# A change to a kernel

A Trainium2 kernel in raw Bass. Each change is traced through the code before it is run; then its result is given, and at the end why.

## The inputs

From the reference program:

~~~python
kernel_name = 'mk_audio_tower_d1_tok_audfeat2048_r4_e97e9c'
~~~

The reference program's inputs, by name, type and shape:

~~~text
x: float32 [128, 375, 512]
L0_attn_Wq: float32 [512, 512]
L0_attn_Wk: float32 [128, 512]
L0_attn_Wv: float32 [128, 512]
L0_attn_Wo: float32 [512, 512]
L0_ffn_gate_w: float32 [512, 8]
L0_ffn_w1: float32 [8, 512, 448]
L0_ffn_w2: float32 [8, 448, 512]
L0_ffn_w3: float32 [8, 512, 448]
L0_ffn_sw1: float32 [512, 448]
L0_ffn_sw2: float32 [448, 512]
L0_ffn_sw3: float32 [512, 448]
L0_ffn_expert_bias: float32 [8]
~~~

## The kernel

This version passes the check below. Parts that the changes do not touch are left out, as marked.

~~~python
from contextlib import ExitStack
import concourse.bass as bass
from concourse import mybir
F32 = mybir.dt.float32
F32R = mybir.dt.float32r
BF16 = mybir.dt.bfloat16
I32 = mybir.dt.int32
U32 = mybir.dt.uint32
ALU = mybir.AluOpType
ACT = mybir.ActivationFunctionType
AX = mybir.AxisListType
P = 128
# ... lines 13 to 17 left out
    def __init__(self, sem, per=1, batches=None):
        self.sem, self.per, self.batches = sem, per, batches
    def at(self, batch, k=None):
        j, off = batch
        if self.batches and isinstance(j, int) and 2 * j + off >= self.batches:
            j, off, k = 0, self.batches - 1, None
        value = 2 * self.per * j + (self.per * off + (self.per if k is None else k))
        return max(value, 0) if isinstance(value, int) else value
class DmaSignal:
    def __init__(self, even, odd, per=1):
        self.sems, self.per = (even, odd), per
    def of(self, batch):
        return self.sems[batch[1] % 2]
    def at(self, batch):
        value = 16 * self.per * batch[0] + 16 * self.per * (batch[1] // 2 + 1)
        return max(value, 0) if isinstance(value, int) else value
def back(batch, k):
    return (batch[0], batch[1] - k)
def audio_tower(nc, x, wq, wk, wv, wo, gate_w, w1, w2, w3, sw1, sw2, sw3, expert_bias, cos, sin, out):
    NB, C3, D = x.shape
    C = C3 // 3
    E, _, HID = w1.shape
    HD = 64
    NH = wq.shape[0] // HD
    NKV = wk.shape[0] // HD
    G = NH // NKV
    QKV = (NH + 2 * NKV) * HD
    QK = (NH + NKV) * HD
    KC = D // P
    HC = 4
    HW = HID // HC
    HG = HID + E
# ... lines 50 to 57 left out
    VW = HD + 1
# ... lines 59 to 62 left out
    with ExitStack() as ctx:
# ... lines 64 to 71 left out
        ps = ctx.enter_context(nc.psum_tensor("ps", [P, 8, 512], F32))
# ... lines 73 to 77 left out
        wqkv = resident("wqkv", [P, KC, QKV])
        woT = resident("woT", [P, KC, D])
        w1g = resident("w1g", [P, KC, HG])
        w3s = resident("w3s", [P, KC, HID])
        w2s = resident("w2s", [P, HC, D])
        TAIL = HID - 3 * P
# ... lines 84 to 95 left out
        vaug = sbuf("vaug", [P, NKV, VW], F32, tower)
        vT = [sbuf(f"vT_{part}", [P, KC, C], F32R, tower) for part in ("high", "low")]
        with ExitStack() as c0:
            s_raw, s_const, s_const2, s_pe, s_hi, s_lo, s_set, s_empty = (
                c0.enter_context(nc.semaphore(n)) for n in
# ... lines 101 to 116 left out
            with nc.Block() as block:
# ... lines 118 to 157 left out
                def _(dve):
# ... lines 159 to 162 left out
                    nc.vector.memset(vaug[:, :, HD:VW], 1.0).then_inc(s_set, 1)
                    dve.wait_ge(s_const2, 2)
                    nc.vector.tensor_copy(tri[:], trif[:]).then_inc(s_set, 1)
                    for n, (_, w, col) in enumerate(jobs):
                        dve.wait_ge(s_hi, n + 1)
                        nc.vector.tensor_tensor(w[1][:, :, col:col + P],
                                                ps[:, n % 2, :].rearrange("p (k m) -> p k m", k=KC),
                                                w[0][:, :, col:col + P].bitcast(F32), ALU.subtract).then_inc(s_lo, 1)
                    for n, (raw, w) in enumerate(direct):
                        dve.wait_ge(s_hi, len(jobs) + n + 1)
                        if n < 2:
                            nc.vector.tensor_tensor(w[1][:], raw[:], w[0][:].bitcast(F32), ALU.subtract).then_inc(s_lo, 1)
# ... lines 175 to 177 left out
                    nc.vector.tensor_tensor(w2s[1][0:TAIL, 3, :], raw_2[0:TAIL, 3, :],
                                            w2s[0][0:TAIL, 3, :].bitcast(F32), ALU.subtract).then_inc(s_lo, 1)
                @block.tensor
                def _(pe):
                    pe.wait_ge(s_raw, 16 * N_LOADS)
                    pe.wait_ge(s_const2, 2)
                    for n, (src, _, _) in enumerate(jobs):
                        if n >= 2:
                            pe.wait_ge(s_lo, n - 1)
                        for k in range(KC):
                            last = nc.tensor.transpose(ps[:, n % 2, k * P:(k + 1) * P], src[:, k * P:(k + 1) * P],
                                                       ident[:])
                        last.then_inc(s_pe, 1)
                @block.scalar
                def _(act):
                    for n, (_, w, col) in enumerate(jobs):
                        act.wait_ge(s_pe, n + 1)
                        nc.scalar.activation(w[0][:, :, col:col + P],
                                             ps[:, n % 2, :].rearrange("p (k m) -> p k m", k=KC),
                                             ACT.Copy).then_inc(s_hi, 1)
                    act.wait_ge(s_raw, 16 * N_LOADS)
                    for raw, w in direct:
                        nc.scalar.activation(w[0][:], raw[:], ACT.Copy).then_inc(s_hi, 1)
# ... lines 201 to 214 left out
        st2, ag2 = one("st2", [P, 6]), one("ag2", [P, 2])
        ve1, rs1 = one("ve1", [P, 1]), one("rs1", [P, 1])
        ve2, rs2 = one("ve2", [P, 1]), one("rs2", [P, 1])
        xn = one("xn", [P, D])
        xT = parts("xT", [P, KC, P])
        rc = one("rc", [P, QK])
        rsn = one("rsn", [P, QK])
        qkT = parts("qkT", [P, NH // 2 + 1, C])
        prob = one("prob", [P, NKV, G * C])
        rden = one("rden", [P, NH])
        attn = one("attn", [P, NH, HD])
        aT = parts("aT", [P, KC, P])
        h2 = pair("h2", [P, D])
        y = pair("y", [P, D])
        yT = parts("yT", [P, KC, P])
# ... lines 230 to 232 left out
        hT = parts("hT", [P, HC, P])
        h3 = pair("h3", [P, D])
# ... lines 235 to 244 left out
        x_in, h3_out, y_out = (dma_signal(n) for n in ("x_in", "h3_out", "y_out"))
        scattered = dma_signal("scattered", 2)
        wo_ps, xT_ps, vT_ps, eT_ps = signal("wo_ps"), signal("xT_ps"), signal("vT_ps"), signal("eT_ps", KC)
        q_ps, yT_ps, kv_ps = signal("q_ps"), signal("yT_ps"), signal("kv_ps")
        up_ps, qk_ps, rT_ps, hT_ps = signal("up_ps", 2), signal("qk_ps", KC), signal("rT_ps"), signal("hT_ps")
        s_ps, o_ps, pv_ps, aT_ps = signal("s_ps", 2), signal("o_ps"), signal("pv_ps", 2), signal("aT_ps")
        rank_ps, dn_ps = signal("rank_ps"), signal("dn_ps")
        xT_hi, vT_hi, yT_hi, v_sb, th_sb = (signal(n) for n in ("xT_hi", "vT_hi", "yT_hi", "v_sb", "th_sb"))
        ex_sb, e_sb, qkT_hi, hT_hi = signal("ex_sb"), signal("e_sb", KC), signal("qkT_hi"), signal("hT_hi")
        tanh_sb, p_sb = signal("tanh_sb", 2), signal("p_sb", 2)
        aT_hi, qk_hi, e_hi, vT_sb = signal("aT_hi"), signal("qk_hi"), signal("e_hi", KC), signal("vT_sb")
        e_norm = signal("e_norm", KC)
        h_sb, st1_sb, ag1_sb, xn_sb = signal("h_sb"), signal("st1_sb"), signal("ag1_sb"), signal("xn_sb")
        h2_sb, st2_sb, ag2_sb, y_sb = signal("h2_sb"), signal("st2_sb"), signal("ag2_sb"), signal("y_sb")
        xT_lo, max_sb, yT_lo = signal("xT_lo"), signal("max_sb", KC), signal("yT_lo")
        rope_sb, nl_sb, ga_sb, gb_sb = signal("rope_sb", 3), signal("nl_sb"), signal("ga_sb"), signal("gb_sb")
        qkT_lo, hT_lo, pick, m16_sb = signal("qkT_lo"), signal("hT_lo"), signal("pick", 12), signal("m16_sb")
        rden_sb, attn_sb, rz_sb = signal("rden_sb", 2), signal("attn_sb", 2), signal("rz_sb")
        e_lo = signal("e_lo", KC)
        h3_sb, aT_lo, place = signal("h3_sb"), signal("aT_lo"), signal("place", 5)
        qk_lo, rope_add, vT_lo, x_scaled = signal("qk_lo"), signal("rope_add"), signal("vT_lo"), signal("x_scaled")
        ve1_sb, rs1_sb, ve2_sb, rs2_sb = signal("ve1_sb"), signal("rs1_sb"), signal("ve2_sb"), signal("rs2_sb")
        past = sem("past")
        def alone(eng):
            eng.sem_inc(past, 1)
        def product(pe, dst, lhs, rhs, rows, c0, c1, lo, at):
            for i, (a, b) in enumerate(PASSES):
                if i == 2:
                    pe.wait_ge(lo, at)
                for k in range(KC):
                    last = nc.tensor.matmul(dst, lhs[a][:rows, k, 0:C], rhs[b][:rows, k, c0:c1],
                                            start=(k == 0 and i == 0), stop=(k == KC - 1 and i == 2))
            return last
# ... lines 278 to 285 left out
            for n in range(NB - 2, NB + LAG):
                static(n)
        QS = 1.0 / float(C) ** 0.25
        RANKS = D - 2 * E
# ... lines 290 to 295 stand in the diff
                def rows_of(table, batch):
                    row0 = C * (2 * batch[0] + batch[1])
                    return table[row0:row0 + C, :] if isinstance(row0, int) else table[bass.ds(row0, C), :]
                def load(b):
                    sp.wait_ge(qk_lo.sem, qk_lo.at(back(b, 2)))
                    sp.wait_ge(vT_ps.sem, vT_ps.at(back(b, 2)))
                    alone(sp)
                    n = 2 * b[0] + b[1]
                    src = x[n] if isinstance(n, int) else x[bass.ds(n, 1)].rearrange("o c d -> (o c) d")
                    sp.dma_start(X[b[1] % 2][0:C, :, :],
                                 src.rearrange("(a c) d -> c a d", a=3)).then_inc(x_in.of(b), 16)
                def step(t, has, n):
# ... lines 308 to 312 left out
                    if has(2):
                        sp.wait_ge(y_sb.sem, y_sb.at(f))
                        alone(sp)
                        sp.dma_start(rows_of(normed, f), y[f[1] % 2][0:C, :]).then_inc(y_out.of(f), 16)
                    if has(3):
                        sp.wait_ge(h3_sb.sem, h3_sb.at(g))
                        alone(sp)
                        sp.dma_start(rows_of(out, g), h3[g[1] % 2][0:C, :]).then_inc(h3_out.of(g), 16)
                each_step(sp, step)
                for b in ((0, NB - 2), (0, NB - 1)):
                    sp.wait_ge(h3_out.of(b), h3_out.at(b))
                    sp.wait_ge(y_out.of(b), y_out.at(b))
            @block.tensor
            def _(pe):
                def turn(bank, src):
                    for k in range(KC):
                        last = nc.tensor.transpose(ps[:, bank, k * C:(k + 1) * C], src[0:C, k * P:(k + 1) * P],
                                                   ident[0:C, 0:C])
                    return last
                def step(t, has, n):
                    a, f, g = back(t, 1), back(t, 2), back(t, 3)
                    p, pf = t[1] % 2, f[1] % 2
                    def down_part(k, part, c=0, last=False):
                        return nc.tensor.matmul(ps[0:C, 6, :], hT[c][:, k, 0:C], w2s[part][:, k, 0:D],
                                                start=(k == 0 and part == 0 and c == 0), stop=last)
                    def scores(i):
                        if i == 0:
                            pe.wait_ge(qk_hi.sem, qk_hi.at(t))
                            pe.wait_ge(qk_lo.sem, qk_lo.at(t))
                            pe.wait_ge(e_lo.sem, e_lo.at(a))
# ... lines 343 to 347 left out
                        for n_, (b, c) in enumerate(PASSES):
                            last = nc.tensor.matmul(ps[:, (i + 1) % 2, :], qk[b][0:C, 0, i * P:(i + 1) * P],
                                                    qk[c][0:C, 1, :], start=(n_ == 0), stop=(n_ == 2))
                        last.then_inc(qk_ps.sem, 1)
                    def turn_weights(j):
                        if j == 0:
                            pe.wait_ge(e_norm.sem, e_norm.at(t))
                        elif j == 2:
                            pe.wait_ge(attn_sb.sem, attn_sb.at(f))
                        elif j == 3:
                            pe.wait_ge(e_lo.sem, e_lo.at(t, 2))
                        for i in range(KC):
                            last = nc.tensor.transpose(ps[:, E_BANK[j], i * P:(i + 1) * P], e[:, i, j * P:(j + 1) * P],
                                                       ident[:])
                        last.then_inc(eT_ps.sem, 1)
                    def blend(j, c, b):
                        return nc.tensor.matmul(ps[0:C, 0, :], vT[b][:, j, :], e_cut[c][:, j, :],
                                                start=(j == 0 and b == 0 and c == 0), stop=(j == KC - 1 and c == 1))
                    def attend(kv):
                        pe.wait_ge(p_sb.sem, p_sb.at(f, kv + 1))
                        for j in range(G):
                            last = nc.tensor.matmul(ps[0:C, 7 - kv, j * VW:(j + 1) * VW],
                                                    prob[0:C, kv, j * C:(j + 1) * C], vaug[0:C, kv, :],
                                                    start=True, stop=True)
                        last.then_inc(pv_ps.sem, 1)
                    if has(0):
# ... lines 374 to 380 stand in the diff
                        scores(3)
                    if has(0):
                        pe.wait_ge(x_in.of(t), x_in.at(t))
                        pe.wait_ge(qkT_lo.sem, qkT_lo.at(f))
                        for k in range(KC):
                            last = nc.tensor.transpose(ps[:, 2, k * C:(k + 1) * C],
                                                       X[p][0:C, 2, k * P:(k + 1) * P], ident[0:C, 0:C])
                        last.then_inc(vT_ps.sem, 1)
                    if has(1):
                        pe.wait_ge(xn_sb.sem, xn_sb.at(a))
                        pe.wait_ge(place.sem, place.at(back(g, 1)))
                        turn(3, xn).then_inc(xT_ps.sem, 1)
                    if has(2):
                        pe.wait_ge(v_sb.sem, v_sb.at(f))
                        pe.wait_ge(gb_sb.sem, gb_sb.at(g))
                        attend(0)
# ... lines 397 to 405 stand in the diff
                        for k in range(3):
                            nc.tensor.transpose(ps[:, 2, k * C:(k + 1) * C], gb[0:C, k * P:(k + 1) * P],
                                                ident[0:C, 0:C])
                        nc.tensor.transpose(ps[0:TAIL, 2, 3 * C:4 * C], gb[0:C, 3 * P:HID],
                                            ident[0:C, 0:C]).then_inc(hT_ps.sem, 1)
                    if has(2):
                        pe.wait_ge(attn_sb.sem, attn_sb.at(f))
                        pe.wait_ge(xT_lo.sem, xT_lo.at(a))
                        turn(3, attn[:, :, :].rearrange("p a b -> p (a b)")).then_inc(aT_ps.sem, 1)
                    if has(0):
# ... lines 416 to 428 stand in the diff
                            for k in range(3):
                                down_part(k, part)
                        pe.wait_ge(hT_lo.sem, hT_lo.at(g))
                        for part in range(2):
                            down_part(3, part)
                        for k in range(3):
                            last = down_part(k, 0, c=1, last=(k == 2))
                        last.then_inc(dn_ps.sem, 1)
                        pe.wait_ge(m16_sb.sem, m16_sb.at(g))
                        pe.wait_ge(aT_lo.sem, aT_lo.at(f))
                        nc.tensor.matmul(ps[0:C, 3, RANKS:RANKS + E], tri[0:C, 0:C], m16[0:C, :],
                                         start=True, stop=True)
# ... lines 441 to 447 stand in the diff
                        pe.wait_ge(hT_lo.sem, hT_lo.at(g))
                        if has(0):
                            pe.wait_ge(vT_sb.sem, vT_sb.at(t))
                        for k in range(NH // 2 + 1):
                            last = nc.tensor.transpose(ps[:, 2 + k // 4, (k % 4) * C:(k % 4 + 1) * C],
# ... lines 453 to 489 stand in the diff
                def hi_part(dst, bank):
                    return nc.scalar.activation(dst[0][:, :, 0:C], ps[:, bank, 0:KC * C].rearrange("p (k c) -> p k c", k=KC),
                                                ACT.Copy)
                def round_scores(b):
                    act.wait_ge(x_in.of(b), x_in.at(b))
                    act.wait_ge(qk_ps.sem, qk_ps.at(back(b, 2)))
                    nc.scalar.activation(X[b[1] % 2][0:C, 0:2, :], X[b[1] % 2][0:C, 0:2, :], ACT.Copy,
                                         scale=QS).then_inc(x_scaled.sem, 1)
                    act.wait_ge(x_scaled.sem, x_scaled.at(b))
                    nc.scalar.activation(qk_high[b[1] % 2][0:C, :, :], X[b[1] % 2][0:C, 0:2, :],
                                         ACT.Copy).then_inc(qk_hi.sem, 1)
                def step(t, has, n):
# ... lines 502 to 509 left out
                        nc.scalar.activation(e[:, i, :], ps[:, (i + 1) % 2, :], ACT.Exp,
                                             bias=negmax[:, i:i + 1],
                                             accum_out=total[:, i:i + 1]).then_inc(e_sb.sem, 1)
                    def weights_hi(j):
                        act.wait_ge(eT_ps.sem, eT_ps.at(t, j + 1))
# ... lines 515 to 525 stand in the diff
                        act.wait_ge(up_ps.sem, up_ps.at(g, 1))
                        act.wait_ge(ga_sb.sem, ga_sb.at(back(g, 1)))
                        nc.scalar.activation(th[0:C, :], ps[0:C, 6, 0:HID], ACT.Tanh, scale=0.5).then_inc(th_sb.sem, 1)
                        act.wait_ge(nl_sb.sem, nl_sb.at(g))
                        act.wait_ge(pick.sem, pick.at(back(g, 1)))
                        nc.scalar.activation(ex[0:C, :], ps[0:C, 6, HID:HG], ACT.Exp, bias=nl[0:C, :],
                                             accum_out=se[0:C, :]).then_inc(ex_sb.sem, 1)
# ... lines 533 to 538 stand in the diff
                        act.wait_ge(kv_ps.sem, kv_ps.at(f))
                        hi_part(xT, 3).then_inc(xT_hi.sem, 1)
                    if has(0):
                        weights(3)
                        act.wait_ge(vT_ps.sem, vT_ps.at(t))
                        act.wait_ge(vT_lo.sem, vT_lo.at(a))
                        nc.scalar.activation(vT_full[:, :, :], ps[:, 2, 0:KC * C].rearrange("p (k c) -> p k c", k=KC),
                                             ACT.Copy).then_inc(vT_sb.sem, 1)
                        act.wait_ge(rz_sb.sem, rz_sb.at(t))
                        for i in range(KC):
                            nc.scalar.activation(e[:, i, :], e[:, i, :], ACT.Copy,
                                                 scale=rz[:, i:i + 1]).then_inc(e_norm.sem, 1)
                    if has(2):
# ... lines 552 to 557 stand in the diff
                        nc.scalar.activation(hT[0][:, 0:3, 0:C], ps[:, 2, 0:3 * C].rearrange("p (k c) -> p k c", k=3),
                                             ACT.Copy)
# ... lines 560 to 573 stand in the diff
                    if has(-1):
# ... lines 575 to 598 stand in the diff
                def lo_part(dst, bank):
                    return nc.vector.tensor_tensor(dst[1][:, :, 0:C], ps[:, bank, 0:KC * C].rearrange(
                        "p (k c) -> p k c", k=KC), dst[0][:, :, 0:C].bitcast(F32), ALU.subtract)
                def step(t, has, n):
                    a, f, g = back(t, 1), back(t, 2), back(t, 3)
                    pa, pf, pg = a[1] % 2, f[1] % 2, g[1] % 2
# ... lines 605 to 610 left out
                    def weights_lo(j):
                        dve.wait_ge(e_hi.sem, e_hi.at(t, j + 1))
                        dve.wait_ge(o_ps.sem, o_ps.at(a))
                        nc.vector.tensor_tensor(e_cut[1][:, j, :], ps[:, E_BANK[j], :], e_cut[0][:, j, :].bitcast(F32),
                                                ALU.subtract).then_inc(e_lo.sem, 1)
                    def normalise(kv):
                        dve.wait_ge(pv_ps.sem, pv_ps.at(f, kv + 1))
                        av = ps[0:C, 7 - kv, 0:G * VW].rearrange("p (j d) -> p j d", j=G)
                        rd_v = rden[0:C, kv * G:(kv + 1) * G]
                        nc.vector.reciprocal(rd_v, av[:, :, HD]).then_inc(rden_sb.sem, 1)
                        dve.wait_ge(rden_sb.sem, rden_sb.at(f, kv + 1))
                        dve.wait_ge(aT_ps.sem, aT_ps.at(g))
                        nc.vector.tensor_tensor(attn[0:C, kv * G:(kv + 1) * G, :], av[:, :, 0:HD],
                                                rd_v[:, :, None].to_broadcast([C, G, HD]),
                                                ALU.mult).then_inc(attn_sb.sem, 1)
# ... lines 626 to 632 left out
                    if has(1):
# ... lines 634 to 636 left out
                        alone(dve)
                        nc.vector.bn_aggr(ag1[0:C, :], st1[0:C, :]).then_inc(ag1_sb.sem, 1)
                    if has(3):
                        dve.wait_ge(th_sb.sem, th_sb.at(g))
                        dve.wait_ge(pick.sem, pick.at(back(g, 1)))
                        nc.vector.tensor_reduce(nl[0:C, :], ps[0:C, 6, HID:HG], AX.X, ALU.max,
# ... lines 643 to 645 left out
                    if has(1):
                        dve.wait_ge(rs1_sb.sem, rs1_sb.at(a))
                        dve.wait_ge(xT_ps.sem, xT_ps.at(f))
                        nc.vector.tensor_scalar(xn[0:C, :], h[pa][0:C, :], ag1[0:C, 0:1], rs1[0:C, :],
                                                ALU.subtract, ALU.mult).then_inc(xn_sb.sem, 1)
                    if has(3):
                        dve.wait_ge(ex_sb.sem, ex_sb.at(g))
                        nc.vector.scalar_tensor_tensor(ga[0:C, :], th[0:C, :], 1.0, ps[0:C, 6, 0:HID],
                                                       ALU.add, ALU.mult).then_inc(ga_sb.sem, 1)
                        dve.wait_ge(ga_sb.sem, ga_sb.at(g))
                        dve.wait_ge(up_ps.sem, up_ps.at(g))
                        dve.wait_ge(hT_ps.sem, hT_ps.at(back(g, 1)))
                        nc.vector.scalar_tensor_tensor(gb[0:C, :], ga[0:C, :], 0.5, ps[0:C, 7, 0:HID],
                                                       ALU.mult, ALU.mult).then_inc(gb_sb.sem, 1)
                    if has(0):
                        maxima(1)
                    if has(3):
                        dve.wait_ge(place.sem, place.at(back(g, 1)))
                        chosen(nc.vector.reciprocal(rse[0:C, :], se[0:C, :]))
                        chosen(nc.vector.tensor_scalar(sc[0:C, :], ex[0:C, :], rse[0:C, :], None, ALU.mult))
                        chosen(nc.vector.tensor_tensor(met[0:C, :], sc[0:C, :], bias_t[0:C, :], ALU.add))
                        alone(dve)
                        chosen(nc.vector.max(v8[0:C, :], met[0:C, :]))
                    if has(1):
                        dve.wait_ge(xT_hi.sem, xT_hi.at(a))
                        lo_part(xT, 3).then_inc(xT_lo.sem, 1)
# ... lines 672 to 678 left out
                    if has(3):
                        alone(dve)
                        chosen(nc.vector.max_index(i8[0:C, :], v8[0:C, :], met[0:C, :]))
                        chosen(nc.vector.tensor_copy(i2[0:C, :], i8[0:C, 0:2]))
                        for k in range(2):
                            chosen(nc.vector.tensor_scalar(oh[0:C, k, :], iota8[0:C, :], i2[0:C, k:k + 1], None,
                                                           ALU.is_equal))
# ... lines 686 to 709 stand in the diff
                        nc.vector.tensor_tensor(rc[0:C, :].rearrange("p (h d) -> p h d", h=heads),
                                                flat.rearrange("p (h d) -> p h d", h=heads),
                                                cos_t[0:C, None, :].to_broadcast([C, heads, HD]),
                                                ALU.mult).then_inc(rope_sb.sem, 1)
                        turned = rsn[0:C, :].rearrange("p (h s d) -> p h s d", h=heads, s=2)
                        for s in range(2):
                            sines = sin_t[0:C, None, s * (HD // 2):(s + 1) * (HD // 2)]
                            nc.vector.tensor_tensor(turned[:, :, s, :], halves[:, :, 1 - s, :],
# ... lines 718 to 723 stand in the diff
                        dve.wait_ge(h2_sb.sem, h2_sb.at(f))
                        nc.vector.bn_stats(st2[0:C, :], h2[pf][0:C, :]).then_inc(st2_sb.sem, 1)
                        dve.wait_ge(st2_sb.sem, st2_sb.at(f))
# ... lines 727 to 750 stand in the diff
                            chosen(nc.vector.scalar_tensor_tensor(junk[0:C, :], sc[0:C, :], 1.0, oh[0:C, k, :],
                                                                  ALU.mult, ALU.mult, accum_out=entry[k][pg][0:C, 1:2]))
                        chosen(nc.vector.tensor_scalar(tokf[:], tokf[:], float(C), None, ALU.add))
                        for k in range(2):
# ... lines 755 to 762 stand in the diff
                        placed(nc.vector.tensor_tensor(base[:, :], ps[:, 3, RANKS + E:RANKS + 2 * E], base[:, :], ALU.add), 2)
                        for k in range(2):
                            placed(nc.vector.scalar_tensor_tensor(junk[0:C, :], posb[0:C, :], 1.0, oh[0:C, k, :],
                                                                  ALU.mult, ALU.mult, accum_out=slotf[0:C, k:k + 1]), 3 + k)
                        placed(nc.vector.tensor_copy(slot[pg][0:C, :], slotf[0:C, :]), 5)
                each_step(dve, step)
            @block.gpsimd
            def _(pool):
                last_entry = pool.to_reg(REGIONS - 1)
                def rstd(b, aggr, ve, rs, aggr_sb, ve_done, rs_done, rs_used):
                    pool.wait_ge(aggr_sb.sem, aggr_sb.at(b))
                    pool.wait_ge(rs_used.sem, rs_used.at(back(b, 1)))
                    alone(pool)
                    nc.gpsimd.tensor_scalar(ve[0:C, :], aggr[0:C, 1:2], EPS, None, ALU.add).then_inc(ve_done.sem, 1)
                    pool.wait_ge(ve_done.sem, ve_done.at(b))
                    alone(pool)
                    nc.gpsimd.tensor_tensor(out=rs[0:C, :], in0=ve[0:C, :], in1=mhalf[0:C, :],
                                            op=ALU.pow).then_inc(rs_done.sem, 1)
                def cut_scores(b):
# ... lines 782 to 784 left out
                    alone(pool)
                    nc.gpsimd.tensor_tensor(out=qk_low[0:C, :, :], in0=X[q][0:C, 0:2, :],
                                            in1=qk_high[q][0:C, :, :].bitcast(F32),
                                            op=ALU.subtract).then_inc(qk_lo.sem, 1)
                def step(t, has, n):
                    a, f, g = back(t, 1), back(t, 2), back(t, 3)
                    if n == 0:
# ... lines 792 to 797 stand in the diff
                        alone(pool)
# ... lines 799 to 810 stand in the diff
                        if has(2):
                            pool.wait_ge(y_sb.sem, y_sb.at(f))
                            alone(pool)
                        cut_scores(back(t, -1))
                    if has(3):
                        pool.wait_ge(pick.sem, pick.at(g))
                        pool.wait_ge(place.sem, place.at(g))
                        alone(pool)
                        for k in range(2):
                            nc.gpsimd.indirect_dma_start(
                                routed, bass.IndirectOffsetOnAxis(ap=slot[g[1] % 2][0:C, k:k + 1], axis=0),
                                entry[k][g[1] % 2][0:C, :], None, bounds_check=last_entry,
                                oob_is_err=False).then_inc(scattered.of(g), 16)
                each_step(pool, step)
                for b in ((0, NB - 2), (0, NB - 1)):
                    pool.wait_ge(scattered.of(b), scattered.at(b))
# ... lines 827 to 831 left out
        with ExitStack() as c1:
# ... lines 833 to 841 left out
            with nc.Block() as block:
# ... lines 843 to 849 left out
                def _(dve):
# ... lines 851 to 856 left out
                    then(nc.vector.tensor_tensor(groups[:], base[0:1, :], skip[:], ALU.subtract))
                    then(nc.vector.tensor_scalar(groups[:], groups[:], float(P - 1), None, ALU.add))
# ... lines 859 to 862 left out
                    then(nc.vector.tensor_scalar(groups[:], groups[:], float(GROUP_TILES - 1),
                                                 float((1 << THIRD) // GROUP_TILES + 1), ALU.add, ALU.mult))
# ... lines 865 to 882 left out
        with ExitStack() as c2:
# ... lines 884 to 886 left out
            FULL = 3
            TAIL = HID - FULL * P
# ... lines 889 to 912 left out
            rT_ps, u_ps, d_ps = tiles("t_rT_ps"), tiles("t_u_ps", 2), tiles("t_d_ps")
# ... lines 914 to 936 left out
            with nc.Block() as block:
                @block.sync
                def _(sp):
                    def at(table, group):
                        n = 2 * group[0] + group[1]
                        return table[0:1, n:n + 1] if isinstance(n, int) else table[0:1, bass.ds(n, 1)]
                    def fetch_entries(group):
# ... lines 944 to 951 left out
                        sp.dma_start(entries[group[1] % 2][:], routed[bass.ds(row, GROUP), :].rearrange(
                            "(p i) c -> p i c", p=P)).then_inc(entries_in.of(group), 16)
                    def fetch_weights(group):
# ... lines 955 to 957 left out
                        sp.dma_start(raws[0][:], w1[bass.ds(ex, 1)].rearrange(
                            "o (k p) h -> p (o k) h", p=P)).then_inc(w_in[0].of(group), 16)
# ... lines 960 to 962 left out
                        sp.dma_start(raws[1][:, :, 0:TAIL], third[:, :, FULL * P:HID]).then_inc(w_in[1].of(group), 16)
                        sp.dma_start(raws[1][:, :, TAIL:HID], third[:, :, 0:FULL * P]).then_inc(w_in[1].of(group), 16)
# ... lines 965 to 967 left out
                        sp.dma_start(raws[2][:, 0:FULL, :], second[:, 0:FULL * P, :].rearrange(
                            "o (k p) h -> p (o k) h", p=P)).then_inc(w_in[2].of(group), 16)
# ... lines 970 to 984 left out
                def _(pe):
                    def turn_rows(group, i):
# ... lines 987 to 989 left out
                        for k in range(KC):
                            last = nc.tensor.transpose(ps[:, i % 2, k * P:(k + 1) * P],
                                                       rows[i][:, k * P:(k + 1) * P], ident[:])
                        last.then_inc(rT_ps.sem, 1)
# ... lines 994 to 1049 left out
                def _(act):
                    def split_up(group, n):
                        act.wait_ge(w_in[n].of(group), w_in[n].at(group))
                        act.wait_ge(u_ps.sem, u_ps.at(block_of(back(group, 2), FULL)))
                        nc.scalar.activation(W13[group[1] % 2][0][:, :, n * HID:(n + 1) * HID], raws[n][:],
                                             ACT.Copy).then_inc(w_hi[n].sem, 1)
                    def split_down(group):
                        act.wait_ge(w_in[2].of(group), w_in[2].at(group))
                        act.wait_ge(d_ps.sem, d_ps.at(tile_of(back(group, 2), T - 1)))
                        nc.scalar.activation(W2[group[1] % 2][0][:], raws[2][:], ACT.Copy).then_inc(w_hi[2].sem, 1)
# ... lines 1060 to 1063 left out
                    def rows_hi(group, i):
                        act.wait_ge(rT_ps.sem, rT_ps.at(tile_of(group, i)))
                        nc.scalar.activation(rT[0][:, :, i * P:(i + 1) * P], ps[:, i % 2, :].rearrange(
                            "p (k c) -> p k c", k=KC), ACT.Copy).then_inc(rT_hi.sem, 1)
# ... lines 1068 to 1073 left out
                    def inner_hi(group, c, n=P):
                        act.wait_ge(gb_sb.sem, gb_sb.at(block_of(group, c)))
                        nc.scalar.activation(uT[0][0:n, c, :], gb[c % 2][0:n, :], ACT.Copy).then_inc(uT_hi.sem, 1)
                    def work(group, first, left):
# ... lines 1078 to 1102 left out
                        nc.scalar.activation(vb[0:TAIL, :], ps[TAIL:P, 4, 0:GROUP], ACT.Copy).then_inc(vb_sb.sem, 1)
# ... lines 1104 to 1271 left out
~~~

## The check

Each version is built for the chip and then run in the instruction-level simulator with its race detector on. The run must end, and the outputs must be finite and agree with the reference within bounds. A version can fail by a data race, a semaphore race, a deadlock, NaN or inf, wrong values, a read of memory that it has not written, or a refusal by the build. The simulator fills memory that was never written with NaN and refuses most reads of bytes that still belong to an earlier tile. The race detector takes semaphore waits and drains, with what follows from them, as order. Queue order serves between TensorE's matmuls and transposes, except in the row-tile case below; on another engine it does not order a compute instruction's write after an earlier compute instruction's read, whatever the distance. It also counts as data races, when nothing orders them, two engines on one PSUM bank and 32-partition quadrant, reads included; two matmuls from different row tiles of one tiling mode into one bank and quadrant; and two Pool instructions in which different Q7 cores both read or both write the same 16 partitions, the cores being counted from each operand's start partition. A wait on an engine's compute instruction covers its earlier compute instructions. Most reads of SBUF or PSUM bytes last written under another tensor's name are refused, padding included.

## Change 1, to the kernel above

~~~diff
--- before.py
+++ after.py
@@ -290,6 +290,7 @@
         CAPF = 50.0
         TANH = 1.0 / (16.0 * CAPF)
         E_BANK = (0, 1, 6, 1)
+        S_BANK = (5, 4)
         with nc.Block() as block:
             @block.sync
             def _(sp):
@@ -374,7 +375,7 @@
                         scores(0)
                         scores(1)
                     if has(3):
-                        pe.wait_ge(tanh_sb.sem, tanh_sb.at(f))
+                        pe.wait_ge(h2_sb.sem, h2_sb.at(g))
                         product(pe, ps[0:C, 7, 0:HID], yT, w3s, P, 0, HID, yT_lo.sem, yT_lo.at(g)).then_inc(up_ps.sem, 1)
                     if has(0):
                         scores(2)
@@ -397,9 +398,12 @@
                         pe.wait_ge(ga_sb.sem, ga_sb.at(g))
                         attend(1)
                     if has(1):
-                        pe.wait_ge(yT_lo.sem, yT_lo.at(g))
+                        pe.wait_ge(tanh_sb.sem, tanh_sb.at(f))
                         pe.wait_ge(xT_hi.sem, xT_hi.at(a))
                         product(pe, ps[0:C, 4, :], xT, wqkv, P, 0, D, xT_lo.sem, xT_lo.at(a)).then_inc(q_ps.sem, 1)
+                    if has(1):
+                        pe.wait_ge(tanh_sb.sem, tanh_sb.at(f))
+                        product(pe, ps[0:C, 5, 0:QKV - D], xT, wqkv, P, D, QKV, xT_lo.sem, xT_lo.at(a)).then_inc(kv_ps.sem, 1)
                     if has(3):
                         pe.wait_ge(gb_sb.sem, gb_sb.at(g))
                         pe.wait_ge(vT_sb.sem, vT_sb.at(t))
@@ -416,13 +420,11 @@
                         turn_weights(0)
                         turn_weights(1)
                         turn_weights(2)
-                    if has(1):
-                        pe.wait_ge(tanh_sb.sem, tanh_sb.at(f))
-                        product(pe, ps[0:C, 5, 0:QKV - D], xT, wqkv, P, D, QKV, xT_lo.sem, xT_lo.at(a)).then_inc(kv_ps.sem, 1)
                     if has(2):
                         pe.wait_ge(aT_hi.sem, aT_hi.at(f))
                         product(pe, ps[0:C, 7, :], aT, woT, P, 0, D, aT_lo.sem, aT_lo.at(f)).then_inc(wo_ps.sem, 1)
                     if has(3):
+                        pe.wait_ge(attn_sb.sem, attn_sb.at(f))
                         pe.wait_ge(e_lo.sem, e_lo.at(t, 3))
                         pe.wait_ge(hT_hi.sem, hT_hi.at(g))
                         for part in range(2):
@@ -441,7 +443,17 @@
                         nc.tensor.matmul(ps[:, 3, RANKS + E:RANKS + 2 * E], ones16[0:C, :], m16[0:C, :],
                                          start=True, stop=True).then_inc(rank_ps.sem, 1)
                     if has(0):
+                        pe.wait_ge(vT_lo.sem, vT_lo.at(t))
+                        pe.wait_ge(e_lo.sem, e_lo.at(t, 1))
+                        for j in range(3):
+                            pe.wait_ge(e_hi.sem, e_hi.at(t, j + 1))
+                            for b in range(2):
+                                blend(j, 0, b)
                         turn_weights(3)
+                    if has(2):
+                        pe.wait_ge(y_sb.sem, y_sb.at(f))
+                        pe.wait_ge(rope_sb.sem, rope_sb.at(a))
+                        turn(4, y[pf]).then_inc(yT_ps.sem, 1)
                     if has(1):
                         pe.wait_ge(rope_add.sem, rope_add.at(a))
                         pe.wait_ge(aT_lo.sem, aT_lo.at(f))
@@ -453,37 +465,32 @@
                                                        rc[0:C, k * P:(k + 1) * P], ident[0:C, 0:C])
                         last.then_inc(rT_ps.sem, 1)
                     if has(0):
-                        pe.wait_ge(vT_lo.sem, vT_lo.at(t))
-                        pe.wait_ge(e_lo.sem, e_lo.at(t, 1))
-                        for j in range(KC):
-                            pe.wait_ge(e_hi.sem, e_hi.at(t, j + 1))
-                            for b in range(2):
-                                blend(j, 0, b)
-                    if has(2):
-                        pe.wait_ge(y_sb.sem, y_sb.at(f))
-                        pe.wait_ge(rope_sb.sem, rope_sb.at(a))
-                        turn(4, y[pf]).then_inc(yT_ps.sem, 1)
+                        pe.wait_ge(e_lo.sem, e_lo.at(t, 3))
+                        for j in range(3):
+                            blend(j, 1, 0)
+                        pe.wait_ge(e_hi.sem, e_hi.at(t, KC))
+                        for b in range(2):
+                            blend(3, 0, b)
+                        for j in range(3, KC):
+                            pe.wait_ge(e_lo.sem, e_lo.at(t, j + 1))
+                            last = blend(j, 1, 0)
+                        last.then_inc(o_ps.sem, 1)
+                    if has(2):
+                        pe.wait_ge(yT_hi.sem, yT_hi.at(f))
+                        pe.wait_ge(h3_sb.sem, h3_sb.at(g))
+                        product(pe, ps[0:C, 6, 0:HG], yT, w1g, P, 0, HG, yT_lo.sem, yT_lo.at(f)).then_inc(up_ps.sem, 1)
                     if has(1):
                         pe.wait_ge(qkT_lo.sem, qkT_lo.at(a))
                         pe.wait_ge(v_sb.sem, v_sb.at(a))
                         pe.wait_ge(rope_sb.sem, rope_sb.at(a))
-                        pe.wait_ge(h2_sb.sem, h2_sb.at(f))
+                        pe.wait_ge(yT_lo.sem, yT_lo.at(f))
                         for kv in range(NKV):
                             r = slice(kv * HD, (kv + 1) * HD)
                             for i, (b, c) in enumerate(PASSES):
-                                last = nc.tensor.matmul(ps[0:C, 5 + 2 * kv, 0:G * C], qkT[b][r, NH // 2, :],
+                                last = nc.tensor.matmul(ps[0:C, S_BANK[kv], 0:G * C], qkT[b][r, NH // 2, :],
                                                         qkT[c][r, 0:G, :].rearrange("p a b -> p (a b)"),
                                                         start=(i == 0), stop=(i == 2))
                             last.then_inc(s_ps.sem, 1)
-                    if has(0):
-                        for j in range(KC):
-                            pe.wait_ge(e_lo.sem, e_lo.at(t, j + 1))
-                            last = blend(j, 1, 0)
-                        last.then_inc(o_ps.sem, 1)
-                    if has(2):
-                        pe.wait_ge(yT_hi.sem, yT_hi.at(f))
-                        pe.wait_ge(h3_sb.sem, h3_sb.at(g))
-                        product(pe, ps[0:C, 6, 0:HG], yT, w1g, P, 0, HG, yT_lo.sem, yT_lo.at(f)).then_inc(up_ps.sem, 1)
                 each_step(pe, step)
             @block.scalar
             def _(act):
@@ -515,11 +522,11 @@
                         act.wait_ge(o_ps.sem, o_ps.at(a))
                         nc.scalar.activation(e_cut[0][:, j, :], ps[:, E_BANK[j], :], ACT.Copy).then_inc(e_hi.sem, 1)
                     def soften(kv):
-                        act.wait_ge(s_ps.sem, s_ps.at(a, kv + 1))
-                        act.wait_ge(pv_ps.sem, pv_ps.at(f))
-                        nc.scalar.activation(prob[0:C, kv, :], ps[0:C, 5 + 2 * kv, 0:G * C], ACT.Tanh,
+                        act.wait_ge(s_ps.sem, s_ps.at(f, kv + 1))
+                        act.wait_ge(pv_ps.sem, pv_ps.at(g))
+                        nc.scalar.activation(prob[0:C, kv, :], ps[0:C, S_BANK[kv], 0:G * C], ACT.Tanh,
                                              scale=TANH).then_inc(tanh_sb.sem, 1)
-                        act.wait_ge(tanh_sb.sem, tanh_sb.at(a, kv + 1))
+                        act.wait_ge(tanh_sb.sem, tanh_sb.at(f, kv + 1))
                         nc.scalar.activation(prob[0:C, kv, :], prob[0:C, kv, :], ACT.Exp,
                                              scale=CAPF).then_inc(p_sb.sem, 1)
                     if has(3):
@@ -533,6 +540,10 @@
                     if has(0):
                         weights(0)
                         weights(1)
+                    if has(2):
+                        soften(0)
+                        soften(1)
+                    if has(0):
                         weights(2)
                     if has(1):
                         act.wait_ge(xT_ps.sem, xT_ps.at(a))
@@ -552,6 +563,10 @@
                         act.wait_ge(aT_ps.sem, aT_ps.at(f))
                         act.wait_ge(wo_ps.sem, wo_ps.at(g))
                         hi_part(aT, 3).then_inc(aT_hi.sem, 1)
+                    if has(0):
+                        weights_hi(0)
+                        weights_hi(1)
+                        weights_hi(2)
                     if has(3):
                         act.wait_ge(hT_ps.sem, hT_ps.at(g))
                         act.wait_ge(dn_ps.sem, dn_ps.at(back(g, 1)))
@@ -560,14 +575,11 @@
                         nc.scalar.activation(hT[0][0:TAIL, 3, 0:C], ps[0:TAIL, 2, 3 * C:4 * C],
                                              ACT.Copy).then_inc(hT_hi.sem, 1)
                     if has(1):
-                        act.wait_ge(kv_ps.sem, kv_ps.at(a))
+                        act.wait_ge(rope_sb.sem, rope_sb.at(a))
                         act.wait_ge(pv_ps.sem, pv_ps.at(f))
                         nc.scalar.activation(vaug[0:C, :, 0:HD], ps[0:C, 5, QK - D:QKV - D].rearrange(
                             "p (g d) -> p g d", g=NKV), ACT.Copy).then_inc(v_sb.sem, 1)
                     if has(0):
-                        weights_hi(0)
-                        weights_hi(1)
-                        weights_hi(2)
                         act.wait_ge(vT_sb.sem, vT_sb.at(t))
                         act.wait_ge(o_ps.sem, o_ps.at(a))
                         nc.scalar.activation(vT[0][:, :, :], vT_full[:, :, :], ACT.Copy).then_inc(vT_hi.sem, 1)
@@ -575,24 +587,20 @@
                         round_scores(back(t, -1))
                     if has(0):
                         weights_hi(3)
+                    if has(2):
+                        act.wait_ge(yT_ps.sem, yT_ps.at(f))
+                        act.wait_ge(up_ps.sem, up_ps.at(g))
+                        hi_part(yT, 4).then_inc(yT_hi.sem, 1)
                     if has(1):
                         act.wait_ge(rT_ps.sem, rT_ps.at(a))
                         act.wait_ge(s_ps.sem, s_ps.at(f))
                         nc.scalar.activation(qkT[0][:, 0:4, :], ps[:, 2, 0:4 * C].rearrange("p (k c) -> p k c", k=4),
                                              ACT.Copy)
                         nc.scalar.activation(qkT[0][:, 4, :], ps[:, 3, 0:C], ACT.Copy).then_inc(qkT_hi.sem, 1)
-                    if has(2):
-                        act.wait_ge(yT_ps.sem, yT_ps.at(f))
-                        act.wait_ge(up_ps.sem, up_ps.at(g))
-                        hi_part(yT, 4).then_inc(yT_hi.sem, 1)
-                    if has(1):
-                        soften(0)
                     if has(0):
                         act.wait_ge(o_ps.sem, o_ps.at(t))
                         act.wait_ge(h2_sb.sem, h2_sb.at(f))
                         nc.scalar.activation(h[p][0:C, :], ps[0:C, 0, :], ACT.Copy).then_inc(h_sb.sem, 1)
-                    if has(1):
-                        soften(1)
                 each_step(act, step)
             @block.vector
             def _(dve):
@@ -686,24 +694,9 @@
                         dve.wait_ge(rank_ps.sem, rank_ps.at(back(g, 1)))
                         nc.vector.tensor_tensor(m16[0:C, :], oh[0:C, 0, :], oh[0:C, 1, :],
                                                 ALU.add).then_inc(m16_sb.sem, 1)
-                    if has(2):
-                        dve.wait_ge(aT_hi.sem, aT_hi.at(f))
-                        lo_part(aT, 3).then_inc(aT_lo.sem, 1)
-                    if has(3):
-                        dve.wait_ge(hT_hi.sem, hT_hi.at(g))
-                        nc.vector.tensor_tensor(hT[1][:, 0:3, 0:C],
-                                                ps[:, 2, 0:3 * C].rearrange("p (k c) -> p k c", k=3),
-                                                hT[0][:, 0:3, 0:C].bitcast(F32), ALU.subtract)
-                        nc.vector.tensor_tensor(hT[0][TAIL:P, 3, 0:C], ps[0:TAIL, 2, 3 * C:4 * C],
-                                                hT[0][0:TAIL, 3, 0:C].bitcast(F32),
-                                                ALU.subtract).then_inc(hT_lo.sem, 1)
-                    if has(0):
-                        weights_lo(0)
-                        weights_lo(1)
-                        weights_lo(2)
                     if has(1):
                         dve.wait_ge(rT_ps.sem, rT_ps.at(f))
-                        dve.wait_ge(v_sb.sem, v_sb.at(a))
+                        dve.wait_ge(kv_ps.sem, kv_ps.at(a))
                         heads = QK // HD
                         flat = ps[0:C, 4:6, :].rearrange("p a b -> p (a b)")[:, 0:QK]
                         halves = flat.rearrange("p (h s d) -> p h s d", h=heads, s=2)
@@ -718,6 +711,21 @@
                                                     sines.to_broadcast([C, heads, HD // 2]),
                                                     ALU.mult).then_inc(rope_sb.sem, 1)
                     if has(2):
+                        dve.wait_ge(aT_hi.sem, aT_hi.at(f))
+                        lo_part(aT, 3).then_inc(aT_lo.sem, 1)
+                    if has(0):
+                        weights_lo(0)
+                        weights_lo(1)
+                        weights_lo(2)
+                    if has(3):
+                        dve.wait_ge(hT_hi.sem, hT_hi.at(g))
+                        nc.vector.tensor_tensor(hT[1][:, 0:3, 0:C],
+                                                ps[:, 2, 0:3 * C].rearrange("p (k c) -> p k c", k=3),
+                                                hT[0][:, 0:3, 0:C].bitcast(F32), ALU.subtract)
+                        nc.vector.tensor_tensor(hT[0][TAIL:P, 3, 0:C], ps[0:TAIL, 2, 3 * C:4 * C],
+                                                hT[0][0:TAIL, 3, 0:C].bitcast(F32),
+                                                ALU.subtract).then_inc(hT_lo.sem, 1)
+                    if has(2):
                         dve.wait_ge(wo_ps.sem, wo_ps.at(f))
                         nc.vector.tensor_tensor(h2[pf][0:C, :], ps[0:C, 7, :], h[pf][0:C, :],
                                                 ALU.add).then_inc(h2_sb.sem, 1)
@@ -727,24 +735,6 @@
                         dve.wait_ge(y_sb.sem, y_sb.at(g))
                         alone(dve)
                         nc.vector.bn_aggr(ag2[0:C, :], st2[0:C, :]).then_inc(ag2_sb.sem, 1)
-                    if has(0):
-                        weights_lo(3)
-                    if has(2):
-                        dve.wait_ge(rs2_sb.sem, rs2_sb.at(f))
-                        dve.wait_ge(y_out.of(back(f, 2)), y_out.at(back(f, 2)))
-                        nc.vector.tensor_scalar(y[pf][0:C, :], h2[pf][0:C, :], ag2[0:C, 0:1], rs2[0:C, :],
-                                                ALU.subtract, ALU.mult).then_inc(y_sb.sem, 1)
-                    if has(1):
-                        dve.wait_ge(qkT_hi.sem, qkT_hi.at(a))
-                        nc.vector.tensor_tensor(qkT[1][:, 0:4, :], ps[:, 2, 0:4 * C].rearrange("p (k c) -> p k c", k=4),
-                                                qkT[0][:, 0:4, :].bitcast(F32), ALU.subtract)
-                        nc.vector.tensor_tensor(qkT[1][:, 4, :], ps[:, 3, 0:C], qkT[0][:, 4, :].bitcast(F32),
-                                                ALU.subtract).then_inc(qkT_lo.sem, 1)
-                    if has(3):
-                        dve.wait_ge(dn_ps.sem, dn_ps.at(g))
-                        dve.wait_ge(h3_out.of(back(g, 2)), h3_out.at(back(g, 2)))
-                        nc.vector.tensor_tensor(h3[pg][0:C, :], ps[0:C, 6, :], h2[pg][0:C, :],
-                                                ALU.add).then_inc(h3_sb.sem, 1)
                     if has(3):
                         dve.wait_ge(scattered.of(back(g, 2)), scattered.at(back(g, 2)))
                         for k in range(2):
@@ -755,8 +745,26 @@
                             last = nc.vector.tensor_copy(entry[k][pg][0:C, 0:1].bitcast(I32), tokf[0:C, :])
                         chosen(last)
                     if has(2):
+                        dve.wait_ge(rs2_sb.sem, rs2_sb.at(f))
+                        dve.wait_ge(y_out.of(back(f, 2)), y_out.at(back(f, 2)))
+                        nc.vector.tensor_scalar(y[pf][0:C, :], h2[pf][0:C, :], ag2[0:C, 0:1], rs2[0:C, :],
+                                                ALU.subtract, ALU.mult).then_inc(y_sb.sem, 1)
+                    if has(3):
+                        dve.wait_ge(dn_ps.sem, dn_ps.at(g))
+                        dve.wait_ge(h3_out.of(back(g, 2)), h3_out.at(back(g, 2)))
+                        nc.vector.tensor_tensor(h3[pg][0:C, :], ps[0:C, 6, :], h2[pg][0:C, :],
+                                                ALU.add).then_inc(h3_sb.sem, 1)
+                    if has(0):
+                        weights_lo(3)
+                    if has(2):
                         dve.wait_ge(yT_hi.sem, yT_hi.at(f))
                         lo_part(yT, 4).then_inc(yT_lo.sem, 1)
+                    if has(1):
+                        dve.wait_ge(qkT_hi.sem, qkT_hi.at(a))
+                        nc.vector.tensor_tensor(qkT[1][:, 0:4, :], ps[:, 2, 0:4 * C].rearrange("p (k c) -> p k c", k=4),
+                                                qkT[0][:, 0:4, :].bitcast(F32), ALU.subtract)
+                        nc.vector.tensor_tensor(qkT[1][:, 4, :], ps[:, 3, 0:C], qkT[0][:, 4, :].bitcast(F32),
+                                                ALU.subtract).then_inc(qkT_lo.sem, 1)
                     if has(3):
                         dve.wait_ge(rank_ps.sem, rank_ps.at(g))
                         placed(nc.vector.tensor_tensor(posb[0:C, :], ps[0:C, 3, RANKS:RANKS + E], base[0:C, :], ALU.add), 1)
@@ -792,6 +800,12 @@
                         cut_scores(t)
                     if has(1):
                         rstd(a, ag1, ve1, rs1, ag1_sb, ve1_sb, rs1_sb, xn_sb)
+                    if has(1):
+                        pool.wait_ge(rope_sb.sem, rope_sb.at(a))
+                        pool.wait_ge(rT_ps.sem, rT_ps.at(f))
+                        alone(pool)
+                        nc.gpsimd.tensor_tensor(out=rc[0:C, :], in0=rc[0:C, :], in1=rsn[0:C, :],
+                                                op=ALU.add).then_inc(rope_add.sem, 1)
                     if has(0):
                         pool.wait_ge(vT_hi.sem, vT_hi.at(t))
                         pool.wait_ge(o_ps.sem, o_ps.at(a))
@@ -799,12 +813,6 @@
                         nc.gpsimd.tensor_tensor(out=vT[1][:, :, 0:C], in0=vT_full[:, :, :],
                                                 in1=vT[0][:, :, 0:C].bitcast(F32),
                                                 op=ALU.subtract).then_inc(vT_lo.sem, 1)
-                    if has(1):
-                        pool.wait_ge(rope_sb.sem, rope_sb.at(a))
-                        pool.wait_ge(rT_ps.sem, rT_ps.at(f))
-                        alone(pool)
-                        nc.gpsimd.tensor_tensor(out=rc[0:C, :], in0=rc[0:C, :], in1=rsn[0:C, :],
-                                                op=ALU.add).then_inc(rope_add.sem, 1)
                     if has(2):
                         rstd(f, ag2, ve2, rs2, ag2_sb, ve2_sb, rs2_sb, y_sb)
                     if has(-1):
~~~

### Trace

1. Hunks in the diff's order.
 - `S_BANK = (5, 4)`: the attention scores move from banks 5 and 7 to 5 and 4.
 - PE up-product, bank 7: the wait becomes `h2_sb.at(g)`.
 - PE q product, bank 4: waits `tanh_sb.at(f)` instead of `yT_lo`. The kv product, bank 5, moves up beside it.
 - PE `down_part`, bank 6: gains `attn_sb.at(f)`.
 - PE `blend`, bank 0, is split around `turn_weights(3)` in bank 1, the y turn in bank 4 and the rc turn in banks 2 and 3. The gate product (bank 6) precedes the score product, which now waits `yT_lo.at(f)`.
 - ACT: `soften` moves to the next step (a to f); `weights_hi(0..2)` and `yT_hi` move earlier; the v copy waits `rope_sb`.
 - DVE: rope moves up; hT, y, h3, `weights_lo(3)`, yT and qkT are reordered.
 - Pool: `rope_add` goes before `vT_lo`.

2. `soften` indices. Scores for batch a are written in step t and softened in step t+1, where that batch is f. It waits `s_ps.at(f, kv + 1)`. With per=2, batch (0,0) needs 1 then 2, and these are the first step's two increments. `prob` is one buffer; its last readers are the g attends, covered by `pv_ps.at(g)`. In the first has(2) step g=(0,-1) gives -2+2=0, which passes at once. `attend` waits `p_sb.at(f, kv+1)`, now raised in the same step. A middle batch j=3, off=0 gives 13 and 14 for the two heads, matching 12 earlier increments. In the last has(2) step f is NB-1, and its scores were made the step before. The indices agree.

3. Does `soften` in the same step block `attend`? In ACT order it follows `weights(0)` and `weights(1)`. PE issues `attend(0)` after `scores(3)`. `soften` needs no PE work of this step beyond scores 0 and 1, nor any DVE work beyond their maxima. `weights(2)` and `xT_hi` come later on ACT, and PE asks for `xT_hi` only after attending. No cycle here.

4. Bank 4 lifetime. In a step: q product, rope read, y turn, yT hi and lo reads, scores kv=1; in the next step the Tanh read, then q again.
 - q after Tanh: `pe.wait_ge(tanh_sb.sem, tanh_sb.at(f))`, both heads.
 - y turn after rope: `rope_sb.at(a)`.
 - scores after the yT reads: `yT_lo.at(f)`, and DVE waited `yT_hi` before that.
 - The dropped `yT_lo.at(g)` before q is implied: scores for f waited it in the previous step, and Tanh follows those scores.
 - At the tail, has(2) without has(1): the y turn waits `y_sb.at(f)`, which descends from attn(f), p(f) and both Tanh reads. Ordered.

5. Bank 5: kv product, rope read on DVE, v copy on ACT, scores kv=0, Tanh. The v copy's `kv_ps` wait became `rope_sb.at(a)`, and DVE waited `kv_ps.at(a)`, which covers the earlier q product too. So ACT and DVE do not read bank 5 together; this matters, since the Trainium skill's PSUM page counts read against read as a collision. Scores wait `v_sb.at(a)` and `rope_sb.at(a)`. Closed.

6. Row tiles: the kv heads use rows 0:64 and 64:128, different row tiles, into banks 5 and 4, so they do not share a bank. The y transpose in bank 4 is separated from the kv=1 scores by the `yT_lo` semaphore.

7. Bank 7: up product (g), gb read, attend(0), normalise, wo product, h2 read. The next up product must follow the previous step's h2 read: `h2_sb.at(g)` is that batch exactly. `attend(0)` waits `gb_sb.at(g)`; wo follows PE's `attn_sb.at(f)` wait. The old `h2_sb.at(f)` on scores has no purpose once scores leave bank 7.

8. Bank 6: attend(1), normalise, `turn_weights(2)`, down, h3 read, gate product. `turn_weights(2)` waits `attn_sb.at(f)`; down waits `e_lo.at(t, 3)` and, for steps lacking has(0), the added `attn_sb`. The gate product waits `h3_sb.at(g)`; without has(3) the preceding `e_lo.at(t, 3)` on PE covers the weight reads. `hT` readers are unchanged.

9. Bank 0 accumulation. The first `blend(0,0,0)` carries start and follows `e_lo.at(t,1)`, so both readers of the j=0 transpose are finished. Between the blend pieces PE writes banks 1, 4, 2 and 3 only; could one of them clear the bits of bank 0? The skill's PSUM page limits the clear to the written bank, so none does. All twelve terms appear: j=0..2 with b=0,1 and c=1, then j=3 likewise; stop falls on `blend(3,1,0)`. `e_hi.at(t, KC)` and `e_lo.at(t, 4)` precede its operands.

10. `turn_weights(3)` uses bank 1 after `e_lo.at(t, 2)`, so the j=1 readers are done. The next step's `scores(0)` in bank 1 waits `e_lo.at(a)`.

11. Bank 3: the aT reads end before the rank products through `aT_lo`. DVE's rank reads could meet ACT's qkT read of bank 3. DVE still issues qkT_lo, which waits `qkT_hi.at(a)`, before `posb`. The yT and qkT swap leaves that standing.

12. Deadlock walk for a full step.
 - PE kv needs `xT_lo`; DVE issues it before rope, and rope then waits `kv_ps`.
 - aT turn, `aT_hi`, `aT_lo` (after rope), wo. `weights_hi(0..2)` follow aT on ACT, `weights_lo` on DVE, then hT hi and lo; down waits these.
 - Pool: `rope_add`, then `vT_lo`. ACT's `vT_hi` follows the v copy, needing only rope. PE blends, then eT 3, then `weights_hi(3)`.
 - DVE h2, ag2, Pool `rs2` (after `vT_lo`), y, then h3, then `weights_lo(3)`. Does y wait on anything after `weights_hi(3)`? It needs `rs2` and `y_out` of two batches back only. h3 needs `dn_ps`, already issued before the blends.
 - PE y turn, rc turn, blend tail needing `weights_lo(3)`; `yT_hi` and `qkT_hi` on ACT precede the `o_ps` wait. Gate product, `yT_lo`, `qkT_lo`, scores.
 Every edge points forward.

13. Buffers with moved accesses. `rc` and `rsn`: rope waits `rT_ps.at(f)`, and that turn waited `rope_add`, so Pool's reads are over. `vaug`: the v copy waits `pv_ps.at(f)`. `qkT`: `s_ps.at(f)`. `yT`: hi waits `up_ps.at(g)`, two increments, the second from this step's bank 7 product; the f increment comes later. `xT`: its last reader is still kv, so `kv_ps.at(f)` holds. The moved entry block keeps the order of its `chosen` counts.

14. Clamps: at tail steps waits such as `e_lo.at(t, 3)` take the `batches` branch and ask for the last full count, which is reached. The wait lines of `scores`, lines 343 to 347, are left out.

15. Forecast: no fault found. The riskiest new access is the kv=1 score product into bank 4, closed by `yT_lo.at(f)` before it and `tanh_sb.at(f)` after it. What remains uncertain lies in lines not printed.

Verdict before the run: it passes the check (chance of passing: 87 in 100).

### Result

The version passed the check. It also gave the right result on a Trainium2 chip.

## Why change 1 passed

A near version failed with a data race:

~~~text
PsumBankConflict: PSUM bank conflict (core 0): Activation READ(ps) and the earlier DVE READ(ps) both use PSUM bank 5, partitions 0-31, and nothing orders them: the earlier instruction is DVE instruction #42 and engine Activation is only synchronized with DVE instructions through #39.
Prior Instruction I-3473 : DVE TensorTensor out=[dt.float32@rsn_set+32:[[640, 125], [64, 10], [1, 32]]] in=[dt.float32@ps_set+2048:[[4096, 125], [64, 10], [1, 32]], dt.float32@sin_t_set+32:[[64, 125], [0, 10], [1, 32]]] op=AluOpType.mult  update:S[rope_sb]++1
[cut]
~~~

From that version to this one:

~~~diff
--- before.py
+++ after.py
@@ -560,9 +560,4 @@
                             nc.scalar.activation(e[:, i, :], e[:, i, :], ACT.Copy,
                                                  scale=rz[:, i:i + 1]).then_inc(e_norm.sem, 1)
-                    if has(1):
-                        act.wait_ge(kv_ps.sem, kv_ps.at(a))
-                        act.wait_ge(pv_ps.sem, pv_ps.at(f))
-                        nc.scalar.activation(vaug[0:C, :, 0:HD], ps[0:C, 5, QK - D:QKV - D].rearrange(
-                            "p (g d) -> p g d", g=NKV), ACT.Copy).then_inc(v_sb.sem, 1)
                     if has(2):
                         act.wait_ge(aT_ps.sem, aT_ps.at(f))
@@ -580,4 +575,9 @@
                         nc.scalar.activation(hT[0][0:TAIL, 3, 0:C], ps[0:TAIL, 2, 3 * C:4 * C],
                                              ACT.Copy).then_inc(hT_hi.sem, 1)
+                    if has(1):
+                        act.wait_ge(rope_sb.sem, rope_sb.at(a))
+                        act.wait_ge(pv_ps.sem, pv_ps.at(f))
+                        nc.scalar.activation(vaug[0:C, :, 0:HD], ps[0:C, 5, QK - D:QKV - D].rearrange(
+                            "p (g d) -> p g d", g=NKV), ACT.Copy).then_inc(v_sb.sem, 1)
                     if has(0):
                         act.wait_ge(vT_sb.sem, vT_sb.at(t))
~~~

The weak place is bank 5 after the kv product. DVE's rope reads `ps[0:C, 4:6, :]`, so it reaches bank 5. ACT's v copy reads `ps[0:C, 5, QK - D:QKV - D]`. The columns differ, but by the check's rule two engines on one bank and quadrant race, reads included, and the Trainium skill's PSUM page says the chip raises a collision there too.

Both readers need kv first. DVE now waits `kv_ps.at(a)`, where the kernel before the change waited `v_sb.at(a)` and so read after the copy. The passing version keeps the pair apart the other way round: `act.wait_ge(rope_sb.sem, rope_sb.at(a))`. With `signal("rope_sb", 3)` that asks for all three rope increments.

The near version's v copy, earlier in ACT's queue, waited `kv_ps.at(a)` and `pv_ps.at(f)`, and neither follows the rope of batch a. Its message shows bank 5, an Activation READ and DVE #42, with ACT synchronized only through #39. The printed DVE operand starts at `ps_set+2048` with `rsn_set+32` and `sin_t_set+32`, which is the `s = 1` rope instruction, the last of the three. The Activation instruction is cut off, but the partner is the v copy: the other printed ACT read of bank 5, `soften(0)`, waits `s_ps.at(f, 1)`, and PE's scores waited `rope_sb` first. The two differing hunks touch only that copy: they move it and replace its `kv_ps` wait.

The trace in hindsight. Step 5 decided it: it names the read-against-read collision in bank 5 and the `rope_sb.at(a)` wait that closes it, which is what the near version lacked.

Step 3 is false in "nor any DVE work beyond their maxima": on ACT the `ex` activation precedes `soften`, and it waits `nl_sb.at(g)`, a DVE reduction of this step. Step 12 is false in "needing only rope": the v copy also waits `pv_ps.at(f)`, and `vT_hi` waits `vT_sb.at(t)` and `o_ps.at(a)`. None of these slips makes a cycle.

Step 14 rested on left-out lines for whether `signal` sets `batches` and for the rest of the waits inside `scores`; the pass settles that these produce no failure in the check.

To carry over. When a change reverses which of two engines reads a PSUM bank first, check that the new second reader waits for every instruction of the first, even where both only read and their columns differ.
